# A change to a kernel

A Trainium2 kernel in Tile for eight cores. Each change is traced through the code before it is run; then its result is given, and at the end why.

## The inputs

From the reference program:

~~~python
kernel_name = 'mk_cond_seq_d2_seqx_r8_4e81e3'
~~~

The reference program's inputs, by name, type and shape, before any split over the cores:

~~~text
x: bfloat16 [2, 512, 144]
cond_1152: bfloat16 [2, 144]
L0_cond_w_adaln: bfloat16 [144, 864]
L0_cond_b_adaln: bfloat16 [864]
L0_cond_w_qkv: bfloat16 [144, 432]
L0_cond_b_qkv: bfloat16 [432]
L0_cond_w_proj: bfloat16 [144, 144]
L0_cond_b_proj: bfloat16 [144]
L0_cond_w_gate: bfloat16 [144, 4]
L0_cond_w1: bfloat16 [4, 144, 576]
L0_cond_b1: bfloat16 [4, 576]
L0_cond_w2: bfloat16 [4, 576, 144]
L0_cond_b2: bfloat16 [4, 144]
L1_cond_w_qkv: bfloat16 [144, 432]
L1_cond_b_qkv: bfloat16 [432]
L1_cond_w_proj: bfloat16 [144, 144]
L1_cond_b_proj: bfloat16 [144]
L1_cond_w_fc1: bfloat16 [144, 576]
L1_cond_b_fc1: bfloat16 [576]
L1_cond_w_fc2: bfloat16 [576, 144]
L1_cond_b_fc2: bfloat16 [144]
L1_cond_w_ada: bfloat16 [144, 864]
L1_cond_b_ada: bfloat16 [864]
~~~

## The kernel

This version passes the check below.

~~~python
import concourse.bass as bass
from concourse import mybir
from concourse.libnrt import (
    PhysicalAddress,
    get_dma_mask_from_physical,
    logical_to_physical_core_id,
)
from concourse.masks import make_identity
BF16 = mybir.dt.bfloat16
F16 = mybir.dt.float16
F32 = mybir.dt.float32
ALU = mybir.AluOpType
ACTF = mybir.ActivationFunctionType
AX = mybir.AxisListType
ENG = mybir.EngineType
C = 144
NTOK = 128
CA, CB = 128, 16
H, HD = 16, 9
PA, PB = 14 * HD, 2 * HD
VW = H * (HD + 1)
E, HID = 4, 576
SCALE = float(HD) ** -0.5
EPS = 1e-6
EXP_SET = "natural_log_exp_and_others"
GELU_SET = "gelu_apprx_tanh_and_others"
def input_shard_spec():
    return {"x": ("core_a", None, None), "cond_1152": ("core_a", None)}
def _engines(src, dst, want, taken):
    free = get_dma_mask_from_physical(src, dst) & ~taken
    mine = [e for e in range(16) if free >> e & 1][:want]
    assert len(mine) == want
    return sum(1 << e for e in mine)
class _InOrder:
    def __init__(self, tc, eng):
        self._tc, self._eng = tc, eng
    def __getattr__(self, name):
        fn = getattr(self._eng, name)
        def call(*a, **k):
            ins = fn(*a, **k)
            self._tc.keep_in_program_order(ins)
            return ins
        return call
def kernel(tc, ins, outs):
    nc = tc.nc
    with (
        tc.tile_pool(name="sb", bufs=1) as sb,
        tc.tile_pool(name="wk", bufs=2) as wk,
        tc.tile_pool(name="pp", bufs=1, space=bass.MemoryType.PSUM) as pp,
    ):
        _Kernel(tc, nc, ins, outs[0], sb, wk, pp).run()
class _Kernel:
    def __init__(self, tc, nc, ins, out, sb, wk, pp):
        self.tc, self.nc, self.ins, self.out = tc, nc, ins, out
        self.sb, self.wk, self.pp = sb, wk, pp
        self.turn = {}
        self.V = _InOrder(tc, nc.vector)
        self.S = _InOrder(tc, nc.scalar)
        self.G = _InOrder(tc, nc.gpsimd)
        self.P = _InOrder(tc, nc.tensor)
    def T(self, name, shape, dt):
        return self.sb.tile(shape, dt, name=name, tag=name)
    BANKS = {"S": (0, 3), "M": (3, 1), "T": (4, 4)}
    def PS(self, tag, shape, dt, name):
        n = 1
        for d in shape[1:]:
            n *= d
        size = 2 if n * (2 if dt == F16 else 4) > 2048 else 1
        lo, num = self.BANKS[tag]
        at = -(-self.turn.get(tag, 0) // size) * size % num
        self.turn[tag] = at + size
        return self.pp.tile(shape, dt, tag=f"{tag}{at}_{size}_{name}", bufs=1, name=name, offset=(lo + at) * 2048)
    def mm2(self, dst, lhs, rhs):
        for c in range(2):
            self.P.matmul(dst, lhsT=lhs(c), rhs=rhs(c), start=c == 0, stop=c == 1)
    def warm(self, n):
        t = self.PS("S", [128, 512], F32, "warm")
        for _ in range(n):
            self.P.matmul(t[:], lhsT=self.zer[:, 0:128], rhs=self.zer[:], start=True, stop=True)
    def load_w(self, eng, t, w, b, cut=CA):
        eng.dma_start(out=t[0:cut, 0], in_=w[0:cut, :])
        eng.dma_start(out=t[0:C - cut, 1], in_=w[cut:C, :])
        if b is not None:
            eng.dma_start(out=t[C - cut:C - cut + 1, 1], in_=b[:].rearrange("(o n) -> o n", o=1))
    def transpose_z(self, z, zp, j):
        for c in range(2):
            self.P.transpose(out=zp[c][:, j * 128:(j + 1) * 128], in_=z[:, c * 128:(c + 1) * 128],
                             identity=self.ident[:])
    def modulation(self, l, ps, tag="T"):
        mp = self.PS(tag, [128, 2 * len(ps)], F32, f"modp{l}_{ps[0]}")
        for n, p in enumerate(ps):
            for ch in range(2):
                lo = p * C + ch * CA
                self.mm2(mp[:, 2 * n + ch:2 * n + ch + 1],
                         lambda c, lo=lo: self.wada[l][:, c, lo:lo + 128],
                         lambda c: self.sc[:, c:c + 1])
        m = self.modT[l]
        for n, p in enumerate(ps):
            col = 2 * {0: 0, 1: 1, 3: 2, 4: 3}[p]
            self.V.tensor_scalar(out=m[:, col:col + 2], in0=mp[:, 2 * n:2 * n + 2],
                                 scalar1=1.0 if p in (1, 4) else 0.0, scalar2=None, op0=ALU.add)
    def gate_rows(self, l, tag):
        self.gp = gp = self.PS(tag, [128, 2, C], F32, f"gatep{l}")
        for n, p in enumerate((2, 5)):
            self.mm2(gp[:, n, :], lambda c: self.scb[:, c, :],
                     lambda c, p=p: self.wada[l][:, c, p * C:(p + 1) * C])
    def gate_out(self, l):
        self.S.activation(self.gate[l][:], self.gp[:], ACTF.Copy)
    def fold_gate(self, pairs, gate):
        for d, s, r in pairs:
            shape = list(d.shape)
            gb = gate[0:r, :]
            for _ in range(len(shape) - 2):
                gb = gb.unsqueeze(1)
            self.G.tensor_tensor(out=d, in0=s, in1=gb.to_broadcast(shape), op=ALU.mult)
    def modulate(self, dst, zp, l, base, on_act=True):
        m = self.modT[l]
        self.V.tensor_scalar(out=dst[0], in0=zp[0], scalar1=m[:, base + 2:base + 3],
                             scalar2=m[:, base:base + 1], op0=ALU.mult, op1=ALU.add)
        if on_act:
            self.S.activation(dst[1], zp[1], ACTF.Identity,
                              scale=m[0:CB, base + 3:base + 4], bias=m[0:CB, base + 1:base + 2])
        else:
            self.V.tensor_scalar(out=dst[1], in0=zp[1], scalar1=m[0:CB, base + 3:base + 4],
                                 scalar2=m[0:CB, base + 1:base + 2], op0=ALU.mult, op1=ALU.add)
    def rstd(self, rs, var):
        self.S.activation(rs, var, ACTF.Ln, bias=self.eps[:])
        self.S.activation(rs, rs, ACTF.Exp, scale=-0.5)
    def ln_apply(self, dst, src, mean, rs):
        self.V.tensor_scalar(out=dst, in0=src, scalar1=mean, scalar2=rs, op0=ALU.subtract, op1=ALU.mult)
    def ln_one(self, xt, l, base, nm, dst, then_gelu):
        V = self.V
        st = self.wk.tile([128, 6], F32, name=f"st{nm}", tag="st1")
        mv = self.wk.tile([128, 2], F32, name=f"mv{nm}", tag="mv1")
        rs = self.wk.tile([128, 1], F32, name=f"rs{nm}", tag="rs1")
        V.bn_stats(st[:], xt)
        V.bn_aggr(mv[:], st[:])
        self.rstd(rs[:], mv[:, 1:2])
        if then_gelu:
            self.S.preload_act_table_set(GELU_SET)
        z = self.zpad[0]
        self.ln_apply(z[:, 0:C], xt, mv[:, 0:1], rs[:])
        zp = [self.PS("S", [128, 128], F16, f"zp{nm}{c}") for c in range(2)]
        self.transpose_z(z, zp, 0)
        if then_gelu:
            self.warm(1)
        self.modulate(dst, (zp[0][:], zp[1][0:CB, :]), l, base, not then_gelu)
    def attention(self, l, rhs_q, rhs_k, lhs_v, late=lambda: None):
        P, V, S, G, PS = self.P, self.V, self.S, self.G, self.PS
        q4, qT, kT, vt, mpad, qA = self.q4, self.qT, self.kT, self.vt, self.mpad, self.qA
        tps, pts = {}, {}
        def wcols(w, c, g):
            return w[:, c, 4 * g:4 * g + 4, :].rearrange("p h d -> p (h d)")
        def mm_keys(dst, g, lo, hi):
            self.mm2(dst, lambda c: wcols(self.wkp, c, g), lambda c: rhs_k(c, lo, hi))
        def first_keys(lo, hi, on_act):
            kp = PS("S", [128, hi - lo], F32, f"kp{l}_0_{lo}")
            mm_keys(kp[:], 0, lo, hi)
            if on_act:
                S.activation(kT[:, 0, lo:hi], kp[:], ACTF.Copy)
            else:
                V.tensor_copy(out=kT[:, 0, lo:hi], in_=kp[:])
        def queries0():
            qp0 = PS("T", [128, 128], F32, f"qpa{l}")
            self.mm2(qp0[:], lambda c: wcols(self.wqp, c, 0), rhs_q)
            for i in (0, 2):
                V.tensor_tensor(out=q4[:, 0, i:i + 2], in0=qp0[:].unsqueeze(1).to_broadcast([128, 2, 128]),
                                in1=self.bmask[:, i:i + 2].unsqueeze(2).to_broadcast([128, 2, 128]), op=ALU.mult)
        def queries(tag):
            qp = PS(tag, [128, 3, 128], F32, f"qpb{l}")
            for g in range(1, 4):
                self.mm2(qp[:, g - 1, :], lambda c: wcols(self.wqp, c, g), rhs_q)
            S.activation(qT[:, 1:4, :], qp[:], ACTF.Copy)
            for i in range(4):
                r = slice(32 * i, 32 * i + 32)
                G.tensor_copy(out=q4[r, 1:4, i, :], in_=qT[r, 1:4, :])
        vp = None
        def values(js):
            for j in js:
                self.mm2(vp[:, j // 2, (j % 2) * VW:(j % 2 + 1) * VW], lambda c: lhs_v(c, j),
                         lambda c: self.wvp[:, c].rearrange("p h d -> p (h d)"))
        def values_out():
            S.activation(vt[:].rearrange("p (a j) h d -> p a (j h d)", a=2), vp[:, :, 0:2 * VW], ACTF.Copy)
        if l == 0:
            first_keys(0, 256, True)
            self.gate_rows(0, "T")
            queries0()
            first_keys(256, 512, True)
            queries("S")
            self.gate_out(0)
            vp = PS("T", [128, 2, 512], F32, f"vp{l}")
            values((0, 1))
            self.after_strips()
        else:
            queries0()
            queries("T")
            self.gate_rows(1, "M")
            self.gate_out(1)
            vp = PS("T", [128, 2, 512], F32, f"vp{l}")
            values((0,))
            first_keys(0, 128, True)
            k23 = PS("T", [128, 2, 512], F32, f"kp{l}_23")
            for g in (2, 3):
                mm_keys(k23[:, g - 2, 0:128], g, 0, 128)
            yield
            first_keys(128, 384, True)
            first_keys(384, 512, False)
            k1 = PS("S", [128, 512], F32, f"kp{l}_1")
            mm_keys(k1[:], 1, 0, 512)
            S.activation(kT[:, 1, :], k1[:], ACTF.Copy)
        om = None
        def score(u, k):
            g, i = u // 2, 2 * (u % 2) + k
            sp = PS("S", [128, 512], F32, f"s{l}_{u}_{k}")
            P.matmul(sp[:], lhsT=q4[:, g, i, :], rhs=kT[:, g, :], start=True, stop=True)
            V.tensor_reduce(out=mpad[:, u, 32 * i:32 * i + 1], in_=sp[:], axis=AX.X, op=ALU.max)
        def sub_max(u, qp=None):
            g, lo = u // 2, 64 * (u % 2)
            if qp is None:
                qp = om[:, 256:384] if u < 6 else PS("S", [128, 128], F32, f"qp{l}_{u}")
            if g == 0:
                for i in (lo // 32, lo // 32 + 1):
                    P.matmul(qp[:], lhsT=self.ident[:], rhs=q4[:, 0, i, :], start=i == lo // 32, stop=False)
            else:
                P.matmul(qp[:], lhsT=self.ident[:], rhs=qT[:, g, :], start=True, stop=False)
            P.matmul(qp[:], lhsT=mpad[:, u, :], rhs=self.ident[:], start=False, stop=True)
            if u < 7:
                S.activation(qA[lo:lo + 64, g, :], qp[lo:lo + 64, :], ACTF.Copy)
            else:
                V.tensor_copy(out=qA[lo:lo + 64, g, :], in_=qp[lo:lo + 64, :])
        def logits(u):
            g = u // 2
            tp = PS("T", [128, 2, 4, 128], F32, f"t{l}_{u}")
            for c in range(4):
                for k in range(2):
                    i = 2 * (u % 2) + k
                    r = slice(32 * i, 32 * i + 32)
                    P.matmul(tp[:, k, c, :], lhsT=kT[r, g, c * 128:(c + 1) * 128], rhs=qA[r, g, :],
                             start=True, stop=True)
            tps[u] = tp
        def exp(u, ks=(0, 1)):
            if u not in pts:
                pts[u] = self.wk.tile([128, 2, 4, 128], F16, name=f"p{l}_{u}", tag="pt", bufs=8)
            a, b = ks[0], ks[-1] + 1
            S.activation(pts[u][:, a:b], tps[u][:, a:b], ACTF.Exp, scale=SCALE)
        def pv(u):
            for k in range(2):
                h = 2 * u + k
                dst = opsum[:, h, :] if u < 7 else last[:, k, :]
                for c in range(4):
                    P.matmul(dst, lhsT=pts[u][:, k, c, :], rhs=vt[:, c, h, :], start=c == 0, stop=c == 3)
        score(0, 0)
        score(0, 1)
        if l == 0:
            k1 = PS("M", [128, 512], F32, f"kp{l}_1")
            mm_keys(k1[:], 1, 0, 512)
            S.activation(kT[:, 1, :], k1[:], ACTF.Copy)
            score(1, 0)
            values((2, 3))
            values_out()
            score(1, 1)
        else:
            values((1, 2, 3))
            values_out()
            score(1, 0)
            score(1, 1)
        if l == 0:
            k2 = PS("T", [128, 512], F32, f"kp{l}_2")
            mm_keys(k2[:], 2, 0, 512)
            qps = PS("T", [128, 2, 128], F32, "qp01")
            sub_max(0, qps[:, 0, :])
            S.activation(kT[:, 2, :], k2[:], ACTF.Copy)
            score(2, 0)
            score(2, 1)
            sub_max(1, qps[:, 1, :])
        else:
            om = PS("M", [128, 512], F32, f"om{l}")
            mm_keys(k23[:, 0, 128:], 2, 128, 512)
            sub_max(0)
            mm_keys(k23[:, 1, 128:], 3, 128, 512)
            S.activation(kT[:, 2:4, :], k23[:], ACTF.Copy)
            score(2, 0)
            score(2, 1)
        logits(0)
        for u in range(1, 8):
            if u == 1 and l == 0:
                exp(0)
                score(3, 0)
                k3 = PS("M", [128, 512], F32, f"kp{l}_3")
                mm_keys(k3[:], 3, 0, 512)
                S.activation(kT[:, 3, :], k3[:], ACTF.Copy)
                om = PS("M", [128, 512], F32, f"om{l}")
                score(3, 1)
                logits(1)
                continue
            sub_max(u)
            if u == 2:
                opsum = om[:, 0:H * (HD + 1)].rearrange("p (h d) -> p h d", h=H)
            exp(u - 1)
            if u < 6:
                score(u + 2, 0)
                score(u + 2, 1)
            elif u == 6:
                pv(0)
            else:
                pv(1)
                pv(2)
                late()
            logits(u)
        exp(7, (0,))
        exp(7, (1,))
        for u in range(3, 7):
            pv(u)
        last = PS("S", [128, 2, HD + 1], F32, f"ol{l}")
        self.warm(1)
        self.normalize(l, opsum, 0, 14)
        pv(7)
        self.normalize(l, last, 14, 16)
        self.warm(1)
        yield
    def normalize(self, l, src, lo, hi):
        n = hi - lo
        rcp = self.T(f"rcp{l}_{lo}", [128, n], F32)
        self.V.reciprocal(rcp[:], src[:, 0:n, HD])
        self.V.tensor_tensor(out=self.zpad[1][:, lo * HD:hi * HD].rearrange("p (h d) -> p h d", h=n),
                             in0=src[:, 0:n, 0:HD], in1=rcp[:].unsqueeze(2).to_broadcast([128, n, HD]),
                             op=ALU.mult)
    def attn_out(self, l, wp, after_proj, res_pe):
        V, S, P, PS = self.V, self.S, self.P, self.PS
        o = self.zpad[1]
        oa = PS("T", [128, 128], F16, f"oTa{l}")
        ob = PS("T", [128, 128], F16, f"oTb{l}")
        yp = PS("T", [128, C], F32, f"y{l}")
        P.transpose(out=oa[0:PA, :], in_=o[:, 0:PA], identity=self.ident[:])
        S.activation(self.oT[0:PA, 0, :], oa[0:PA, :], ACTF.Copy)
        for n, r in enumerate(res_pe):
            P.matmul(yp[:], lhsT=self.ident[:], rhs=r, start=n == 0, stop=False)
        P.transpose(out=ob[0:PB, :], in_=o[:, PA:C], identity=self.ident[:])
        V.tensor_copy(out=self.oT[0:PB, 1, :], in_=ob[0:PB, :])
        P.matmul(yp[:], lhsT=self.oT[0:PA, 0, :], rhs=wp[0:PA, 0, :], start=False, stop=False)
        P.matmul(yp[:], lhsT=self.oT[:, 1, :], rhs=wp[:, 1, :], start=False, stop=True)
        after_proj()
        return yp
    def run(self):
        tc, nc, ins, T, PS = self.tc, self.nc, self.ins, self.T, self.PS
        V, S, G, P = self.V, self.S, self.G, self.P
        sy = nc.sync
        S.preload_act_table_set(EXP_SET)
        xb = T("xb", [128, 4, C], BF16)
        sy.dma_start(out=xb[:], in_=ins["x"][0, :, :].rearrange("(p j) c -> p j c", j=4))
        self.eps = T("eps", [128, 1], F32)
        self.zer = T("zer", [128, 512], BF16)
        cond = T("cond", [128, 2], BF16)
        V.memset(cond[:], 0.0)
        V.memset(self.eps[:], EPS)
        cv = ins["cond_1152"][0, :]
        S.dma_start(out=cond[:, 0:1], in_=cv[0:CA].rearrange("(p o) -> p o", o=1))
        G.dma_start(out=cond[0:CB, 1:2], in_=cv[CA:C].rearrange("(p o) -> p o", o=1))
        self.wada = [T(f"wada{l}", [128, 2, 6 * C], BF16) for l in range(2)]
        wada = self.wada
        V.memset(wada[0][:, 1], 0.0)
        V.memset(self.zer[:], 0.0)
        self.warm(7)
        sy.dma_start(out=wada[0][:, 0], in_=ins["L0_cond_w_adaln"][0:CA, :])
        sy.dma_start(out=wada[0][0:CB, 1], in_=ins["L0_cond_w_adaln"][CA:C, :])
        sy.dma_start(out=wada[0][CB:CB + 1, 1], in_=ins["L0_cond_b_adaln"][:].rearrange("(o n) -> o n", o=1))
        wqkv = [T(f"wqkv{l}", [128, 2, 3 * C], BF16) for l in range(2)]
        S.dma_start(out=wqkv[0][:, 0], in_=ins["L0_cond_w_qkv"][0:CA, :])
        G.dma_start(out=wqkv[0][0:CB, 1], in_=ins["L0_cond_w_qkv"][CA:C, :])
        G.dma_start(out=wqkv[0][CB:CB + 1, 1], in_=ins["L0_cond_b_qkv"][:].rearrange("(o n) -> o n", o=1))
        pe_own = nc.tensor.partition_id() % 4
        self.sc = sc = T("c_silu", [128, 2], F16)
        wqp = T("wqp", [128, 2, H, 32], F16)
        wkp = T("wkp", [128, 2, H, 32], F16)
        wvp = T("wvp", [128, 2, H, HD + 1], F16)
        hT0 = T("hT0", [128, 2, 512], F16)
        V.memset(wqp[:], 0.0)
        V.memset(wkp[:], 0.0)
        V.memset(wvp[:], 0.0)
        V.memset(hT0[:, 1, :], 0.0)
        V.memset(sc[:], 0.0)
        V.memset(sc[0:32, 1:2], 1.0)
        self.ident = T("ident", [128, 128], F16)
        G.memset(self.ident[:], 0.0)
        tc.keep_in_program_order(nc.gpsimd.affine_select(
            out=self.ident[:], in_=self.ident[:], pattern=[[-1, 128]], base=0, channel_multiplier=1,
            compare_op=ALU.not_equal, fill=1.0))
        G.memset(hT0[0:32, 1, :], 1.0)
        self.bmask = T("bmask", [128, 4], F16)
        G.memset(self.bmask[:], 0.0)
        for i in range(4):
            G.memset(self.bmask[32 * i:32 * i + 32, i:i + 1], 1.0)
        self.zpad = [T(f"zpad{i}", [128, 256], F16) for i in range(4)]
        for z in self.zpad:
            V.memset(z[:, C:256], 0.0)
        self.modT = [T(f"modT{l}", [128, 8], F32) for l in range(2)]
        self.gate = [T(f"gate{l}", [128, 2, C], F32) for l in range(2)]
        self.scb = T("c_bcast", [128, 2, 128], F16)
        def prep(l, dst, base, at):
            w = wqkv[l][:, :, base * C:(base + 1) * C].rearrange("p k (h d) -> p k h d", d=HD)
            G.tensor_copy(out=dst[:, 0, :, at:at + HD], in_=w[:, 0])
            G.tensor_copy(out=dst[0:CB + 1, 1, :, at:at + HD], in_=w[0:CB + 1, 1])
        one = T("brow", [32, 1], F32)
        G.memset(one[:], 1.0)
        tc.keep_in_program_order(nc.gpsimd.affine_select(
            out=one[:], in_=one[:], pattern=[[0, 1]], base=-CB, channel_multiplier=1,
            compare_op=ALU.is_equal, fill=0.0))
        G.tensor_scalar(out=wkp[0:32, 1, :, 0:1].rearrange("p h o -> p (h o)"),
                        in0=one[:].to_broadcast([32, H]), scalar1=-1.0, scalar2=None, op0=ALU.mult)
        G.tensor_copy(out=wvp[0:32, 1, :, HD:HD + 1].rearrange("p h o -> p (h o)"),
                      in_=one[:].to_broadcast([32, H]))
        st = T("st0", [128, 4, 6], F32)
        mv = T("mv0", [128, 4, 2], F32)
        rs = T("rs0", [128, 4], F32)
        ex = T("c_ex", [128, 2], F32)
        S.activation(ex[:], cond[:], ACTF.Exp, scale=-1.0)
        V.bn_stats(st[:, 0, :], xb[:, 0, :])
        V.bn_stats(st[:, 1, :], xb[:, 1, :])
        V.bn_aggr(mv[:, 0, :], st[:, 0, :])
        V.tensor_scalar(out=ex[:], in0=ex[:], scalar1=1.0, scalar2=None, op0=ALU.add)
        V.bn_aggr(mv[:, 1, :], st[:, 1, :])
        self.rstd(rs[:, 0:2], mv[:, 0:2, 1])
        V.bn_stats(st[:, 2, :], xb[:, 2, :])
        V.reciprocal(ex[:], ex[:])
        V.bn_stats(st[:, 3, :], xb[:, 3, :])
        V.tensor_tensor(out=sc[:, 0:1], in0=cond[:, 0:1], in1=ex[:, 0:1], op=ALU.mult)
        V.tensor_tensor(out=sc[0:CB, 1:2], in0=cond[0:CB, 1:2], in1=ex[0:CB, 1:2], op=ALU.mult)
        V.bn_aggr(mv[:, 2, :], st[:, 2, :])
        V.bn_aggr(mv[:, 3, :], st[:, 3, :])
        self.rstd(rs[:, 2:4], mv[:, 2:4, 1])
        for j in range(2):
            self.ln_apply(self.zpad[j][:, 0:C], xb[:, j, :], mv[:, j, 0:1], rs[:, j:j + 1])
        self.modulation(0, (0, 1))
        for j in range(2, 4):
            self.ln_apply(self.zpad[j][:, 0:C], xb[:, j, :], mv[:, j, 0:1], rs[:, j:j + 1])
        prep(0, wqp, 0, 1)
        prep(0, wkp, 1, 1)
        G.tensor_copy(out=self.scb[:], in_=sc[:].unsqueeze(2).to_broadcast([128, 2, 128]))
        prep(0, wvp, 2, 0)
        self.mpad = T("mpad", [128, 8, 128], F16)
        G.memset(self.mpad[:].bitcast(F32), 0.0)
        self.q4 = T("q4", [128, 4, 4, 128], F16)
        G.memset(self.q4[:, 1:4].bitcast(F32), 0.0)
        zp = [[PS("S" if c else "T", [128, 256], F16, f"zp0_{i}{c}") for c in range(2)] for i in range(2)]
        for i in range(2):
            for j in range(2):
                self.transpose_z(self.zpad[2 * i + j], zp[i], j)
            cs = slice(i * 256, (i + 1) * 256)
            self.modulate((hT0[:, 0, cs], hT0[0:CB, 1, cs]), (zp[i][0][:], zp[i][1][0:CB, :]), 0, 0)
        self.modulation(0, (3, 4))
        xown = T("xown", [128, C], BF16)
        pid = nc.sync.partition_id()
        sy.dma_start(out=xown[:],
                     in_=ins["x"][0, bass.ds((pid % 4) * 128, 128), :].rearrange("(p j) c -> j p c", j=4))
        wproj = [T(f"wproj{l}", [128, 2, C], BF16) for l in range(2)]
        self.load_w(sy, wproj[0], ins["L0_cond_w_proj"], ins["L0_cond_b_proj"], PA)
        wgate = T("wgate", [128, 2, E], BF16)
        w1 = T("w1", [128, 2, E, HID], BF16)
        w1d = ins["L0_cond_w1"]
        sy.dma_start(out=w1[:, 0], in_=w1d[:, 0:CA, :].rearrange("e c h -> c e h"))
        w2 = T("w2", [128, E, 5, C], BF16)
        w2d = ins["L0_cond_w2"]
        for e in range(E):
            sy.dma_start(out=w2[:, e, 0:4, :], in_=w2d[e, 0:512, :].rearrange("(k p) c -> p k c", p=128))
        sy.dma_start(out=w2[0:64, :, 4, :], in_=w2d[:, 512:576, :].rearrange("e p c -> p e c"))
        sy.dma_start(out=w2[64:65, :, 4, :], in_=ins["L0_cond_b2"][:, :].rearrange("(o e) c -> o e c", o=1))
        self.load_w(sy, wqkv[1], ins["L1_cond_w_qkv"], ins["L1_cond_b_qkv"])
        self.load_w(sy, wproj[1], ins["L1_cond_w_proj"], ins["L1_cond_b_proj"], PA)
        wf1 = T("wf1", [128, 2, HID], BF16)
        wf2 = T("wf2", [128, 5, C], BF16)
        wf2d = ins["L1_cond_w_fc2"]
        sy.dma_start(out=wf2[:, 0:4, :], in_=wf2d[0:512, :].rearrange("(k p) c -> p k c", p=128))
        sy.dma_start(out=wf2[0:64, 4, :], in_=wf2d[512:576, :])
        sy.dma_start(out=wf2[64:65, 4, :], in_=ins["L1_cond_b_fc2"][:].rearrange("(o c) -> o c", o=1))
        def late_loads():
            G.memset(wgate[:], 0.0)
            G.memset(w1[:, 1].bitcast(F32), 0.0)
            G.memset(wada[1][:, 1].bitcast(F32), 0.0)
            G.memset(wf1[:, 1].bitcast(F32), 0.0)
            self.load_w(sy, wgate, ins["L0_cond_w_gate"], None)
            sy.dma_start(out=w1[0:CB, 1], in_=w1d[:, CA:C, :].rearrange("e c h -> c e h"))
            sy.dma_start(out=w1[CB:CB + 1, 1], in_=ins["L0_cond_b1"][:, :].rearrange("(o e) h -> o e h", o=1))
            self.load_w(sy, wada[1], ins["L1_cond_w_ada"], ins["L1_cond_b_ada"])
            self.load_w(sy, wf1, ins["L1_cond_w_fc1"], ins["L1_cond_b_fc1"])
        self.qT = T("qT", [128, 4, 128], F16)
        self.kT = T("kT", [128, 4, 512], F16)
        self.vt = T("vt", [128, 4, H, HD + 1], F16)
        self.qA = T("qA", [128, 4, 128], F16)
        self.oT = T("oT", [128, 2, 128], F16)
        self.wqp, self.wkp, self.wvp = wqp, wkp, wvp
        own = hT0[:].rearrange("p c (j t) -> p c j t", j=4)
        at0 = self.attention(0, lambda c: own[:, c, :, bass.ds(pe_own * 32, 32)],
                             lambda c, lo, hi: hT0[:, c, lo:hi],
                             lambda c, j: hT0[:, c, j * 128:(j + 1) * 128],
                             lambda: [self.modulation(1, (0, 1), "S"), self.modulation(1, (3, 4), "S")])
        self.after_strips = late_loads
        next(at0)
        G.memset(self.oT[:, 1, :], 0.0)
        G.memset(self.oT[0:32, 1, :], 1.0)
        wpf = [T(f"wpf{l}", [128, 2, C], F16) for l in range(2)]
        for l in range(2):
            G.memset(wpf[l][:, 1, :], 0.0)
        w2f = T("w2f", [128, E, 5, C], F16)
        G.memset(w2f[64:128, :, 4, :], 0.0)
        wf2f = T("wf2f", [128, 5, C], F16)
        G.memset(wf2f[64:128, 4, :], 0.0)
        hm = T("hm", [128, E, 5, 128], F16)
        hf_ = T("hf", [128, 5, 128], F16)
        G.memset(hm[64:128, :, 4, :], 0.0)
        G.memset(hm[64:65, :, 4, :], 1.0)
        G.memset(hf_[64:128, 4, :], 0.0)
        G.memset(hf_[64:65, 4, :], 1.0)
        hTm = T("hTm", [128, 2, 128], F16)
        G.memset(hTm[:, 1, :], 0.0)
        G.memset(hTm[0:32, 1, :], 1.0)
        hT1 = T("hT1", [128, 4, 2, 128], F16)
        G.memset(hT1[:, :, 1, :], 0.0)
        G.memset(hT1[0:32, :, 1, :], 1.0)
        oall = T("oall", [128, 2, 4, C], BF16)
        G.memset(oall[:], 0.0)
        def proj_pairs(l):
            return ((wpf[l][0:PA, 0, :], wproj[l][0:PA, 0, :], PA),
                    (wpf[l][0:PB + 1, 1, :], wproj[l][0:PB + 1, 1, :], PB + 1))
        self.fold_gate(proj_pairs(0), self.gate[0][:, 0, :])
        self.fold_gate([(w2f[:, e, 0:4, :], w2[:, e, 0:4, :], 128) for e in range(E)]
                       + [(w2f[0:65, :, 4, :], w2[0:65, :, 4, :], 65)], self.gate[0][:, 1, :])
        prep(1, wqp, 0, 1)
        prep(1, wkp, 1, 1)
        prep(1, wvp, 2, 0)
        with tc.collective(replica_groups=[list(range(8))], shared_outs=[hT1[:], oall[:]], sems=3) as cc:
            self.rest(cc, xown, wpf, w1, w2f, wgate, wf1, wf2f, hm, hf_, hTm, hT1, oall, proj_pairs, wf2)
    def rest(self, cc, xown, wpf, w1, w2f, wgate, wf1, wf2f, hm, hf_, hTm, hT1, oall,
             proj_pairs, wf2):
        tc, nc, T, PS = self.tc, self.nc, self.T, self.PS
        V, S, G, P = self.V, self.S, self.G, self.P
        sem_h, sem_near, sem_far = cc.sems
        x1 = T("x1", [128, C], F32)
        yp = self.attn_out(0, wpf[0], lambda: self.warm(4), (xown[:],))
        self.ln_one(yp[:], 0, 4, "m", (hTm[:, 0, :], hTm[0:CB, 1, :]), True)
        def hidden(dst, w, nm, k0=0, k1=4, tag="S"):
            p = PS(tag, [128, k1 - k0, 128], F32, f"h{nm}{k0}")
            for k in range(k0, k1):
                lo = k * 128
                self.mm2(p[:, k - k0, :], lambda c: w[:, c, lo:lo + 128], lambda c: hTm[:, c, :])
            S.activation(dst[:, k0:k1, :], p[:], ACTF.Gelu_apprx_tanh)
        S.activation(x1[:], yp[:], ACTF.Copy)
        lg = T("lg", [128, 8], F32)
        V.memset(lg[:], -3.0e38)
        lp = PS("T", [128, E], F32, "lp")
        self.mm2(lp[:], lambda c: hTm[:, c, :], lambda c: wgate[:, c, :])
        hidden(hm[:, 0, 0:4, :], w1[:, :, 0, :], "m0", 0, 2)
        hidden(hm[:, 0, 0:4, :], w1[:, :, 0, :], "m0", 2, 4)
        rp = PS("T", [64, E, 128], F32, "hrem")
        for e in range(E):
            self.mm2(rp[:, e, :], lambda c: w1[:, c, e, 512:576], lambda c: hTm[:, c, :])
        V.tensor_copy(out=lg[:, 0:E], in_=lp[:])
        top = T("top", [128, 8], F32)
        V.max(out=top[:], in_=lg[:])
        nmid = T("nmid", [128, 1], F32)
        V.tensor_scalar(out=nmid[:], in0=top[:, 0:1], scalar1=top[:, 1:2], scalar2=-0.5, op0=ALU.add, op1=ALU.mult)
        msk = T("msk", [128, E], F32)
        V.tensor_scalar(out=msk[:], in0=lg[:, 0:E], scalar1=top[:, 1:2], scalar2=0.5, op0=ALU.is_ge, op1=ALU.mult)
        th = T("th", [128, E], F32)
        S.activation(th[:], lg[:, 0:E], ACTF.Tanh, bias=nmid[:])
        S.activation(hm[0:64, :, 4, :], rp[:], ACTF.Gelu_apprx_tanh)
        hidden(hm[:, 1, 0:4, :], w1[:, :, 1, :], "m1")
        hidden(hm[:, 2, 0:4, :], w1[:, :, 2, :], "m2", tag="M")
        hidden(hm[:, 3, 0:4, :], w1[:, :, 3, :], "m3", 0, 2)
        hidden(hm[:, 3, 0:4, :], w1[:, :, 3, :], "m3", 2, 4)
        cw = T("cw", [128, E], F32)
        V.scalar_tensor_tensor(out=cw[:], in0=th[:], scalar=1.0, in1=msk[:], op0=ALU.add, op1=ALU.mult)
        x2 = T("x2", [128, C], F32)
        acc = [x1]
        def expert(e):
            ep = PS("T", [128, C], F32, f"ep{e}")
            for n, k in enumerate((4, 0, 1, 2, 3)):
                P.matmul(ep[:], lhsT=hm[:, e, k, :], rhs=w2f[:, e, k, :], start=n == 0, stop=n == 4)
            V.scalar_tensor_tensor(out=x2[:], in0=ep[:], scalar=cw[:, e:e + 1], in1=acc[0][:], op0=ALU.mult, op1=ALU.add)
            acc[0] = x2
        S.preload_act_table_set(EXP_SET)
        for e in range(E):
            expert(e)
        self.warm(6)
        self.ln_one(x2[:], 1, 0, "a", (hT1[:, 0, 0, :], hT1[0:CB, 0, 1, :]), False)
        for arm in tc.SwitchCoreId([ENG.Pool]):
            me = arm.pa.phys
            chip = me - me % 8
            taken, transfers = 0, []
            for d in (1, 2, 3):
                pd = chip + ((me % 8) ^ d)
                m = _engines(me, pd, 5, taken)
                taken |= m
                pa = PhysicalAddress.from_phys(pd)
                transfers.append(bass.RemoteDMATransfer(
                    dma_engine_mask=m,
                    pieces=[([src], [bass.Dst(dst, rid=arm.pa.rid, pnc=pa.pnc, write_sem=sem_h.sem)])
                            for src, dst in ((hT1[:, 0, 0, :], hT1[:, d, 0, :]),
                                             (hT1[0:CB, 0, 1, :], hT1[0:CB, d, 1, :]))]))
            cc.remote_dma_fused(transfers)
        at1 = self.attention(1, lambda c: hT1[:, 0, c, :],
                             lambda c, lo, hi: hT1[:, lo // 128:hi // 128, c, :],
                             lambda c, j: hT1[:, j, c, :])
        next(at1)
        self.warm(2)
        cc.wait_inc(sem_h, 15, acquire=[hT1[:, 1:4]])
        next(at1)
        self.fold_gate(proj_pairs(1), self.gate[1][:, 0, :])
        self.fold_gate([(wf2f[:, 0:4, :], wf2[:, 0:4, :], 128), (wf2f[0:65, 4, :], wf2[0:65, 4, :], 65)],
                       self.gate[1][:, 1, :])
        xhi = T("xhi", [128, C], F16)
        xlo = T("xlo", [128, C], F16)
        G.tensor_copy(out=xhi[:], in_=x2[:])
        G.tensor_tensor(out=xlo[:], in0=x2[:], in1=xhi[:], op=ALU.subtract)
        x3 = T("x3", [128, C], F32)
        yp = self.attn_out(1, wpf[1], lambda: self.warm(4), (xhi[:], xlo[:]))
        self.ln_one(yp[:], 1, 4, "f", (hTm[:, 0, :], hTm[0:CB, 1, :]), True)
        hidden(hf_[:, 0:4, :], wf1, "f", 0, 2)
        rp = PS("T", [64, 128], F32, "frem")
        self.mm2(rp[:], lambda c: wf1[:, c, 512:576], lambda c: hTm[:, c, :])
        S.activation(hf_[0:64, 4, :], rp[:], ACTF.Gelu_apprx_tanh)
        hidden(hf_[:, 0:4, :], wf1, "f", 2, 4)
        V.tensor_copy(out=x3[:], in_=yp[:])
        fp = PS("T", [128, C], F32, "fp")
        for n, k in enumerate((4, 0, 1, 2, 3)):
            P.matmul(fp[:], lhsT=hf_[:, k, :], rhs=wf2f[:, k, :], start=n == 0, stop=n == 4)
        xo = T("xo", [128, C], BF16)
        V.tensor_tensor(out=xo[:], in0=fp[:], in1=x3[:], op=ALU.add)
        for arm in tc.SwitchCoreId([ENG.Pool]):
            me = arm.pa.phys
            rank = arm.logical % 8
            root = logical_to_physical_core_id(arm.logical - rank, arm.node_id_4, trn_type="TRN2")
            assert root // 8 == me // 8
            if rank == 0:
                for j in range(4):
                    nc.gpsimd.tensor_copy(out=oall[0:32, 0, j, :], in_=xo[32 * j:32 * j + 32, :])
                cc.wait_inc(sem_near, 3 * 8, acquire=[oall[:, 0]])
                cc.wait_inc(sem_far, 4 * 8, acquire=[oall[:, 1]])
            else:
                pa = PhysicalAddress.from_phys(root)
                r = rank % 4
                sem_out = sem_far if rank // 4 else sem_near
                cc.remote_dma_fused([bass.RemoteDMATransfer(
                    dma_engine_mask=_engines(me, root, 8, 0),
                    pieces=[([xo[32 * j:32 * j + 32, :]],
                             [bass.Dst(oall[32 * r:32 * r + 32, rank // 4, j, :], rid=arm.pa.rid, pnc=pa.pnc,
                                       write_sem=sem_out.sem)]) for j in range(4)])])
        for b, eng in ((0, nc.sync), (1, nc.scalar)):
            eng.dma_start(out=self.out[b].rearrange("(p j) c -> p (j c)", j=4),
                          in_=oall[:, b].rearrange("p j c -> p (j c)"))
~~~

## The check

Each version is built for the chip and then run in the instruction-level simulator with its race detector on. The run must end, and the outputs must be finite and agree with the reference within bounds. A version can fail by a data race, a semaphore race, a deadlock, NaN or inf, wrong values, a read of memory that it has not written, or a refusal by the build. The simulator fills memory that was never written with NaN and refuses most reads of bytes that still belong to an earlier tile. Tile gives a tile its slot at its first write; tiles of one tag take their slots in the order in which the code first writes them, while other ready work may be reordered; a deadlock over slots is found when the kernel is built. The race detector takes semaphore waits and drains, with what follows from them, as order. Queue order serves between TensorE's matmuls and transposes, except in the row-tile case below; on another engine it does not order a compute instruction's write after an earlier compute instruction's read, whatever the distance. It also counts as data races, when nothing orders them, two engines on one PSUM bank and 32-partition quadrant, reads included; two matmuls from different row tiles of one tiling mode into one bank and quadrant; and two Pool instructions in which different Q7 cores both read or both write the same 16 partitions, the cores being counted from each operand's start partition. A wait on an engine's compute instruction covers its earlier compute instructions. Most reads of SBUF or PSUM bytes last written under another tensor's name are refused, padding included.

## Change 1, to the kernel above

~~~diff
--- before.py
+++ after.py
@@ -195,18 +195,35 @@
             queries0()
             queries("T")
             self.gate_rows(1, "M")
-            self.gate_out(1)
             vp = PS("T", [128, 2, 512], F32, f"vp{l}")
             values((0,))
             first_keys(0, 128, True)
+            qw = PS("S", [128, 2, 2, 128], F32, "qw")
+            for c in range(2):
+                P.matmul(qw[:, c], lhsT=self.wkT[:, c, :], rhs=q4[:, 0, 0:2, :], start=True, stop=True)
+            V.tensor_copy(out=self.qw[:, 0], in_=qw[:, 0])
+            S.activation(self.qw[:, 1], qw[:, 1], ACTF.Copy)
+            self.gate_out(1)
             k23 = PS("T", [128, 2, 512], F32, f"kp{l}_23")
             for g in (2, 3):
                 mm_keys(k23[:, g - 2, 0:128], g, 0, 128)
+            self.warm(1)
+            sd = [PS("S", [128, 512], F32, f"s{l}_0_{k}") for k in range(2)]
+            k1 = PS("S", [128, 512], F32, f"kp{l}_1")
+            def direct(k, lo, hi):
+                self.mm2(sd[k][:, lo:hi], lambda c: self.qw[:, c, k, :], lambda c: rhs_k(c, lo, hi))
+            mm_keys(k1[:, 0:128], 1, 0, 128)
+            direct(0, 0, 128)
+            direct(1, 0, 128)
             yield
-            first_keys(128, 384, True)
-            first_keys(384, 512, False)
-            k1 = PS("S", [128, 512], F32, f"kp{l}_1")
-            mm_keys(k1[:], 1, 0, 512)
+            direct(0, 128, 512)
+            V.tensor_reduce(out=mpad[:, 0, 0:1], in_=sd[0][:], axis=AX.X, op=ALU.max)
+            k0 = PS("M", [128, 384], F32, f"kp{l}_0")
+            mm_keys(k0[:], 0, 128, 512)
+            S.activation(kT[:, 0, 128:512], k0[:], ACTF.Copy)
+            direct(1, 128, 512)
+            V.tensor_reduce(out=mpad[:, 0, 32:33], in_=sd[1][:], axis=AX.X, op=ALU.max)
+            mm_keys(k1[:, 128:512], 1, 128, 512)
             S.activation(kT[:, 1, :], k1[:], ACTF.Copy)
         om = None
         def score(u, k):
@@ -249,9 +266,9 @@
                 dst = opsum[:, h, :] if u < 7 else last[:, k, :]
                 for c in range(4):
                     P.matmul(dst, lhsT=pts[u][:, k, c, :], rhs=vt[:, c, h, :], start=c == 0, stop=c == 3)
-        score(0, 0)
-        score(0, 1)
         if l == 0:
+            score(0, 0)
+            score(0, 1)
             k1 = PS("M", [128, 512], F32, f"kp{l}_1")
             mm_keys(k1[:], 1, 0, 512)
             S.activation(kT[:, 1, :], k1[:], ACTF.Copy)
@@ -260,10 +277,10 @@
             values_out()
             score(1, 1)
         else:
+            score(1, 0)
+            score(1, 1)
             values((1, 2, 3))
             values_out()
-            score(1, 0)
-            score(1, 1)
         if l == 0:
             k2 = PS("T", [128, 512], F32, f"kp{l}_2")
             mm_keys(k2[:], 2, 0, 512)
@@ -275,12 +292,12 @@
             sub_max(1, qps[:, 1, :])
         else:
             om = PS("M", [128, 512], F32, f"om{l}")
+            sub_max(0)
+            score(2, 0)
             mm_keys(k23[:, 0, 128:], 2, 128, 512)
-            sub_max(0)
+            score(2, 1)
             mm_keys(k23[:, 1, 128:], 3, 128, 512)
             S.activation(kT[:, 2:4, :], k23[:], ACTF.Copy)
-            score(2, 0)
-            score(2, 1)
         logits(0)
         for u in range(1, 8):
             if u == 1 and l == 0:
@@ -580,6 +597,13 @@
         S.preload_act_table_set(EXP_SET)
         for e in range(E):
             expert(e)
+        wt = PS("T", [128, 2, 128], F16, "wkT")
+        for c in range(2):
+            P.transpose(out=wt[:, c, :], in_=self.wkp[:, c, 0:4, :].rearrange("p h d -> p (h d)"),
+                        identity=self.ident[:])
+        self.wkT = T("wkT", [128, 2, 128], F16)
+        V.tensor_copy(out=self.wkT[:], in_=wt[:])
+        self.qw = T("qw", [128, 2, 2, 128], F16)
         self.warm(6)
         self.ln_one(x2[:], 1, 0, "a", (hT1[:, 0, 0, :], hT1[0:CB, 0, 1, :]), False)
         for arm in tc.SwitchCoreId([ENG.Pool]):
@@ -601,7 +625,6 @@
                              lambda c, lo, hi: hT1[:, lo // 128:hi // 128, c, :],
                              lambda c, j: hT1[:, j, c, :])
         next(at1)
-        self.warm(2)
         cc.wait_inc(sem_h, 15, acquire=[hT1[:, 1:4]])
         next(at1)
         self.fold_gate(proj_pairs(1), self.gate[1][:, 0, :])
~~~

### Trace

1. Hunks in order.
 - Attention, `l == 1`: `gate_out(1)` moves down. PSUM `qw` (tag S) and its two copies into SBUF `self.qw` appear, then a `warm(1)`, then S tiles `sd[0]`, `sd[1]`, `k1`, and tag M tile `k0`. `direct` replaces the scores of unit 0, and the group 0 and group 1 keys are split at column 128 around the `yield`.
 - `score(0, *)` becomes layer 0 only.
 - In layer 1, `score(1, *)` moves ahead of `values((1, 2, 3))`.
 - In layer 1, `sub_max(0)` and `score(2, 0)` move ahead of the group 2 keys, and `score(2, 1)` sits between the two `mm_keys`.
 - `rest`: two transposes into T tile `wt`, a copy to SBUF `wkT`, and allocation of `self.qw`.
 - `self.warm(2)` before `cc.wait_inc` goes.

2. Algebra of `direct`. `wt[:, c, :]` is the transpose of `wkp[:, c, 0:4, :]`, so `wkT[p, c, ch]` equals `wkp[ch, c, p]` with p = 32·head + d. The matmul with `lhsT=self.wkT[:, c, :]` and `rhs=q4[:, 0, 0:2, :]` contracts p and gives [ch, k, token]. Then `self.qw[:, c, k, :]` against `rhs_k(c, lo, hi)` contracts ch over c = 0, 1 and gives [token, key]. That is the old `q4[:, 0, k].T @ kT[:, 0]`, reassociated. Head k = 0, 1 goes to `mpad[:, 0, 0:1]` and `[..., 32:33]`, the columns 32·i that `score(0, k)` wrote.

3. Could rows of c = 1 above the bias carry rubbish? `V.memset(wkp[:], 0.0)` covers all of `wkp`; `prep` writes rows 0 to 16 at columns 1 to 9, and `one` is nonzero only at row 16. Rows 17 to 127 of `qw[:, 1]` are therefore zero, and `hT1` there holds finite 0 or 1 from its memsets. The -1 in key dim 0 meets query dim 0, where `wqp` has a zero column, so it adds nothing.

4. Precision: these scores feed only the row maximum. The logits still come from `kT` and `qA`, and the maximum cancels between numerator and the ones column of `vt`. A rounding difference at fp16 level shifts the exponent slightly and divides out.

5. First use of the new names. `self.wkT` is fully written by `V.tensor_copy` from both halves of `wt`, which the two transposes fill. `self.qw[:, 0]` is written by V and `[:, 1]` by S before the first `direct`. `self.qw` is bound in `rest` before `next(at1)` starts the generator body. `wkp` holds layer 1 weights, since `prep(1, wkp, 1, 1)` comes before `rest`. The transposes are fp16 in and out, 128 contiguous columns, starting at bytes 0 and 256, so every pair fills an aligned word, which is the form the Trainium skill's PSUM page gives as landing each element at its own address.

6. Sizes. PSUM `qw` is 2·2·128·4 = 2048 bytes, one bank, and each matmul writes half of it. `wt` is 512 bytes, size 1. SBUF grows by 512 + 1024 bytes per partition. The largest holders seen are `pt` at 8·2048 and arrays of 5 to 9 KiB, so growth is small against the partition.

7. Bank `qw` is read by V for `[:, 0]` and by S for `[:, 1]`. Does that collide? Both touch the same bank and all quadrants, and the PSUM page counts read against read. Nothing in the kernel orders them, but both are accesses to one PSUM tensor, and Tile serializes any same-bank pair of two engines within a tensor. The second matmul's write against V's read falls under the same tracking. The copies run one after the other.

8. S ring, three banks. Let `kp1_0_0` take bank a. Then `qw` takes a+1, `warm` a+2, `sd[0]` a, `sd[1]` a+1, `k1` a+2. The first writes come as `k1`, `sd[0]`, `sd[1]`.
 - `k1` needs only the warm matmul finished.
 - `sd[0]` needs the S copy of the keys.
 - `sd[1]` needs both `qw` copies, which the `direct(0, ...)` matmuls already need.
 No tile waits for something issued later on its own queue. Next, `score(1, 0)` takes a after the `sd[0]` reduce, `score(1, 1)` takes a+1 after the `sd[1]` reduce, `score(2, 0)` takes a+2 after `S.activation(kT[:, 1, :], k1[:], ...)`, and `score(2, 1)` takes a. Every release is written earlier in the code.

9. M bank: `gp`, then `k0`, then `om`. `gate_out(1)` reads `gp` before the `yield`; `k0` is written after it, and is copied out before `sub_max(0)` first writes `om`. `k0` is 1536 bytes. The chain is linear.

10. T ring, shifted by `wt`. Does the phase matter? If `queries0` takes position 0, `qpb` is 1, `vp` 2-3, `k23` 0-1. If it takes 1, `qpb` is 2, `vp` rounds to 0-1, `k23` 2-3. The other two phases also leave `vp` and `k23` disjoint. `logits(0)` takes the `vp` pair after `values_out()`, and `logits(1)` the `k23` pair after its S copy. Both come earlier in program order.

11. Clearing of bits. `direct(0, 0, 128)` ends its group, then `direct(0, 128, 512)` starts with `start=True` in the same bank. The first_mm flag clears bits across the bank but not data, so columns 0 to 127 survive and the reduce sees 512 written columns. `k1` behaves the same. The `mm_keys` on `k23` and the `values` groups are each closed before another starts in their bank.

12. `score(2, 0)` now precedes the copy into `kT[:, 2:4, :]`: is it stale? In `score`, g = u // 2 = 1, so it reads `kT[:, 1]` and `q4[:, 1, 0]`. `kT[:, 1]` was copied from `k1` just after the `yield` part. `score(2, 1)` is likewise group 1. `score(3, *)` runs inside the loop and is also group 1; `score(4, *)` comes in trip u = 2, after group 2 is copied.

13. `score(1, *)` and `logits(0)` read `kT[:, 0, :]`. Columns 0 to 127 come from `first_keys(0, 128, True)`, and 128 to 511 from `k0`. The 384-wide rhs is `hT1[:, 1:4, c, :]`, shape [128, 3, 128], which matches.

14. Remote data. Before the `yield`, `direct` and `mm_keys` read only `hT1[:, 0:1]`, the core's own block. Blocks 1 to 3 are read only after `cc.wait_inc(sem_h, 15, acquire=[hT1[:, 1:4]])`. The removed `warm(2)` carried no wait and fed no reader, and counts for `sem_h` are untouched.

15. Engine order for a cycle. PE meets `qw` matmuls (need `q4` from V), the partial `k23`, warm, then `direct` (needs V and S copies). S runs the `qT` copy, key copy, `qw` copy, `gate_out`. V runs the `q4` products and the `qw` copy. After the `yield`, PE, V and S each wait only on earlier entries, and `sub_max(0)` waits on the `sd[1]` reduce, which precedes it.

16. Forecast: no fault was found. The riskiest new access is the pair of reads of bank `qw` by V and S, closed by Tile's same-bank serialization within one tensor. The next is `score(2, 0)` before the late key copy, closed by `g, i = u // 2, ...` giving group 1. The version is expected to pass.

Verdict before the run: it passes the check (chance of passing: 89 in 100).

### Result

The version passed the check.

## Why change 1 passed

A near version deadlocked:

~~~text
concourse.bass_interp.DeadlockException: Deadlock detected!
Tile warm_1381 (needed by I-1382, InstMatmult from kernel.py::40) is waiting for a slot of tag 'S2_1_warm' of pool 'pp' (bufs=1); live tiles on the bytes of that tag's free slots: s1_0_0_1372.
If tiles on the same bytes must be live at the same time, give one of them other bytes, for example with offset= or a larger ring window.
Core 0, ins I-1383, InstMatmult from kernel.py::40 deadlocked waiting for instruction I-1382, InstMatmult from kernel.py::40 to start in instruction I-1383
[cut]
~~~

From that version to this one:

~~~diff
--- before.py
+++ after.py
@@ -626,5 +626,4 @@
                              lambda c, j: hT1[:, j, c, :])
         next(at1)
-        self.warm(2)
         cc.wait_inc(sem_h, 15, acquire=[hT1[:, 1:4]])
         next(at1)
~~~

The place most likely to break is the three-bank S ring (`"S": (0, 3)`). Before the `yield`, layer 1 now leaves three S tiles open: `sd[0]`, `sd[1]` and `k1`. Each has columns 0 to 127 written, and the rest follow after the `yield`. All three banks are held, so no S tile may be first written until `sd[0]` has been reduced.

Removing `self.warm(2)` keeps this true: the next S tile is then `score(1, 0)`, written after that reduce.

The near version kept the line. `warm` draws a tile through `PS("S", ...)`, which lands on `sd[0]`'s bank, and the message names both: `S2_1_warm` waits while `s1_0_0` is live. `self.P` keeps TensorE instructions in program order, so `direct(0, 128, 512)` stands behind the warm matmuls. The reduce that would end `sd[0]` needs that matmul, so the slot never frees. I-1383 waiting for I-1382 is likely the second warm matmul behind the first.

The rule comes from the code (ring size and program order) and the message (slot wait). In the kernel before change 1, `first_keys(0, 128, True)` wrote and copied out its S tile before the `yield`, so no S tile was left half written and `warm(2)` had a free bank.

On a chip. No chip run of this version is shown, and a pass in the simulator leaves that open.

The trace in hindsight. The forecast was right. Step 8 decided it: its ring count (`sd[0]` on a, `sd[1]` on a+1, `k1` on a+2, then `score(1, 0)` on a after the reduce) holds, and the message puts a at S2.

Step 14's "The removed `warm(2)` carried no wait" holds for counts from other cores but is false for slots: it takes an S tile, and here its first write would wait for `sd[0]`. The trace therefore never saw that the removal is what avoids a deadlock.

The pass settles, for the simulator, the bank sharing of `qw` in step 7 and the bit clearing in step 11.

To carry over. When a change leaves tiles of a PSUM ring half written across a `yield`, count the open tiles against the banks and check every tile of that ring first written in between, warm-up matmuls included, on an engine kept in program order.
